# A change to a kernel

A Trainium2 kernel in raw Bass. Each change is traced through the code before it is run; then its result is given, and at the end why.

## The inputs

The reference program's inputs, by name, type and shape:

~~~text
x: float32 [8, 256, 256]
ctx_1024: float32 [8, 256, 256]
mask_BxS2_bf1: bool [8, 256]
mask_BxSxS2_bf1: bool [8, 256, 256]
L0_xattn_Wq: float32 [256, 256]
L0_xattn_Wk: float32 [256, 256]
L0_xattn_Wv: float32 [256, 256]
L0_xattn_Wo: float32 [256, 256]
L0_xattn_bo: float32 [256]
L0_ffn_Wq: float32 [256, 256]
L0_ffn_bq: float32 [256]
L0_ffn_Wk: float32 [256, 256]
L0_ffn_bk: float32 [256]
L0_ffn_Wv: float32 [256, 256]
L0_ffn_bv: float32 [256]
L0_ffn_Wo: float32 [256, 256]
L0_ffn_bo: float32 [256]
L0_ffn_router_w: float32 [256, 1]
L0_ffn_router_b: float32 [1]
L0_ffn_W1: float32 [4, 256, 1024]
L0_ffn_b1: float32 [4, 1024]
L0_ffn_W2: float32 [4, 1024, 256]
L0_ffn_b2: float32 [4, 256]
L0_ffn_ln1_g: float32 [256]
L0_ffn_ln1_b: float32 [256]
L0_ffn_ln2_g: float32 [256]
L0_ffn_ln2_b: float32 [256]
~~~

## The kernel

This version passes the check below. Parts that the changes do not touch are left out, as marked.

~~~python
import numpy as np
import concourse.bass as bass
from concourse import mybir
from contextlib import ExitStack
F32 = mybir.dt.float32
BF16 = mybir.dt.bfloat16
U8 = mybir.dt.uint8
I32 = mybir.dt.int32
ALU = mybir.AluOpType
ACT = mybir.ActivationFunctionType
AX = mybir.AxisListType
P = 128
BATCH, SEQ, E = 8, 256, 256
HEADS, HD = 16, 16
DFF, EXPERTS = 1024, 4
TT = SEQ // P
KC = E // P
GROUPS, GH = 4, 4
TERMS = 6
SHIFT_ROW = TERMS * HD
Q_LOADS = ((0, 0, 3), (3, 1, 2), (5, 2, 1))
K_LOADS = ((0, 0, 3), (3, 0, 2), (5, 0, 1))
STACK_LOADS = len(Q_LOADS) + len(K_LOADS)
HALF = HEADS // 2
SCALE = float(HD) ** -0.5
EPS = 1e-5
MASKED = 1e30
CREDIT = 2
ONE = 1
N_CONST = 9
# ... lines 31 to 36 stand in the diff
    ctx = ExitStack()
    with ctx:
        def sb(name, shape, dt=F32):
            return ctx.enter_context(nc.sbuf_tensor(name, shape, dt))
        def sem(name):
            return ctx.enter_context(nc.semaphore(name))
        def dram(name, shape, dt):
            return nc.dram_tensor(name, shape, dt, kind="Internal").ap()
        w_attn = sb("w_attn", [P, 8, KC, E])
# ... lines 46 to 48 left out
        bias_qk = sb("bias_qk", [P, 2, KC])
# ... lines 50 to 52 left out
        w1 = sb("w1", [P, EXPERTS, KC, DFF])
        w2 = sb("w2", [P, EXPERTS, MC, E])
        flat = w1[:, :, :, :].rearrange("p a b c -> p (a b c)")
        SLOT = TT * E
        def view(n, slots):
            return flat[:, n * SLOT:(n + slots) * SLOT]
        xb = view(0, 2).rearrange("p (s t e) -> p s t e", s=2, t=TT)
        cb = view(2, 2).rearrange("p (s t e) -> p s t e", s=2, t=TT)
        xT = view(4, 2).rearrange("p (s t e) -> p s t e", s=2, t=KC)
# ... lines 62 to 68 stand in the diff
        bias_all = sb("bias_all", [P, BATCH * TT, SEQ], BF16)
        seen = sb("seen", [P, BATCH * TT])
        nan_all = sb("nan_all", [P, BATCH * TT])
# ... lines 72 to 77 stand in the diff
        o_raw = sb("o_raw", [P, SEQ])
        rden = sb("rden", [P, TT, GH])
        o_norm = sb("o_norm", [P, TT, E])
        o_t = sb("o_t", [P, KC, SEQ])
        xres = sb("xres", [P, TT, E])
        resid = sb("resid", [P, TT, E])
        stats = sb("stats", [P, TT, 6])
# ... lines 85 to 90 left out
        route = sb("route", [P, 6, TILES])
        route_i = sb("route_i", [P, TILES], I32)
        onehot = sb("onehot", [P, EXPERTS, TILES])
        count_a = sb("count_a", [P, EXPERTS, TILES])
        count_b = sb("count_b", [P, EXPERTS, TILES])
        small = sb("small", [P, 6, EXPERTS])
        small_i = sb("small_i", [P, EXPERTS], I32)
        tile_no = sb("tile_no", [P, SORTED])
        tile_e = sb("tile_e", [P, 2, SORTED])
        expert_of = sb("expert_of", [P, SORTED], I32)
        token_of = sb("token_of", [P, SORTED], I32)
        bias_q_scaled = sb("bias_q_scaled", [P, KC])
        x2s = sb("x2s", [P, TT, E])
        iota = sb("iota", [P, P])
        token_no = sb("token_no", [P, TILES])
        near = sb("near", [P, 2, 4], I32)
        pick = sb("pick", [P, TILES, SORTED])
        b1_sb = v_all[:, :, :].rearrange("p t e -> p (t e)").rearrange("p (n f) -> p n f", n=EXPERTS)
        sel = probs[:, :, :, :].rearrange("p s h (b e) -> p (s h b) e", e=P)[:, 0:TILES, :]
# ... lines 110 to 113 left out
        xg_t = o_t[:, 0, :].rearrange("p (c t) -> p c t", c=KC)
        z_a, z_b = resid[:, 0, :], resid[:, 1, :]
        z_c = x2s[:, 0, :]
        z_out, x1g = o_norm[:, 0, :], o_norm[:, 1, :]
        bank = [ctx.enter_context(nc.psum_tensor(f"bank{i}", [P, 512], F32)) for i in range(8)]
# ... lines 119 to 132 left out
        s_nan = sem("nan_ready")
        s_stats, s_aggr, s_rstd, s_ln = sem("stats_done"), sem("aggr_done"), sem("rstd_done"), sem("ln_done")
        s_tx, s_tc = sem("x_transposed"), sem("ctx_transposed")
        s_xT, s_cT = sem("xT_ready"), sem("cT_ready")
        s_proj = {o: sem(f"{o}_projected") for o in "qkv"}
        s_full = {o: sem(f"{o}_full_ready") for o in "qk"}
        s_hi = {o: sem(f"{o}_hi_ready") for o in "qk"}
# ... lines 140 to 146 stand in the diff
        s_vones = sem("v_ones_ready")
        s_mm = sem("max_scores_ready")
        s_max = sem("max_taken")
        s_nt = sem("negmax_transposed")
        s_ntc = sem("negmax_t_ready")
        s_sc = sem("scores_ready")
        s_exp = sem("probs_ready")
# ... lines 154 to 157 left out
        s_on = sem("o_norm_ready")
# ... lines 159 to 165 left out
        s_end = sem("attention_batch_done")
# ... lines 167 to 172 left out
        s_sel, s_sum = sem("token_picks_ready"), sem("tokens_summed")
# ... lines 174 to 188 left out
        s_src = sem("src_staged")
        s_y1, s_y2 = sem("ln1_scaled"), sem("x2_ready")
        s_f1, s_f2 = sem("ln2_scaled"), sem("ln2_shifted")
        x_d, c_d, m_d, out_d = io["x"], io["ctx"], io["mask"], io["out"]
        OPS = {"q": 0, "k": 1}
        V = {n: vec[:, i, :] for i, n in enumerate(VECS)}
        block = ctx.enter_context(nc.Block())
        def tiles(b):
            return slice(b * TT, b * TT + TT) if isinstance(b, int) else bass.ds(b * TT, TT)
        def rows(b):
            return slice(b * SEQ, b * SEQ + SEQ) if isinstance(b, int) else bass.ds(b * SEQ, SEQ)
        def each_unit(eng, unit):
            for g in range(GROUPS):
                unit(0, g, 0, 0, True, True)
            with eng.Fori(0, BATCH // 2 - 1) as p:
# ... lines 204 to 210 left out
            return (b, g + 1, s) if g < 3 else (b + 1, 0, 1 - s)
        def is_last(b, g):
            return isinstance(b, int) and b == BATCH - 1 and g == GROUPS - 1
        def two_ahead(b, g, s, r):
            return (b, g + 2, s, r) if g < 2 else (b + 1, g - 2, 1 - s, r + s)
        @block.sync
        def _(sp):
# ... lines 218 to 237 stand in the diff
                    sp.dma_start(stack_q[HD * r:HD * (r + n), s, hs, :],
                                 q_dram[B, part:part + 1, :, hs, :].to_broadcast([n, HD, HALF, SEQ])).then_inc(s_stack[s][half], 16)
                for r, p0, n in K_LOADS:
                    sp.dma_start(stack_k[HD * r:HD * (r + n), s, hs, :],
                                 k_dram[B, p0:p0 + n, :, hs, :].rearrange("r d h k -> (r d) h k")).then_inc(s_stack[s][half], 16)
            def shift_row(U, g, s):
                sp.wait_ge(s_ntc, ONE + U + 1)
# ... lines 245 to 260 left out
            sp.dma_start(iota[:, :], io["iota"].partition_broadcast(P)).then_inc(s_const, 16)
            sp.dma_start(token_no[:, :], io["token_no"]).then_inc(s_const, 16)
            sp.dma_start(tile_no[:, :], io["tile_no"].partition_broadcast(P)).then_inc(s_const, 16)
            sp.dma_start(rb_sb[:, :], io["rb"].partition_broadcast(P)).then_inc(s_const, 16)
            sp.dma_start(pad_sb[:, :], io["pad"]).then_inc(s_const, 16)
            sp.dma_start(w_attn[:, 3:, :, :], io["w_attn"][3:].rearrange("n (c p) e -> p n c e", p=P)).then_inc(s_const, 16)
            for a in range(2):
                B0 = a * BATCH
                if a == 0:
                    def step(b, s):
                        sp.wait_ge(s_tx, b + 1)
                        load_x_in(b + 2, s)
# ... lines 273 to 279 stand in the diff
                        step(b, b)
# ... lines 281 to 303 stand in the diff
                    if not is_last(b, g):
# ... lines 305 to 313 stand in the diff
                        load_xres(b)
                    if a == 0 and g == 3 and not first:
                        store_x1(b - 1)
                    if a == 1 and g == 3 and not first:
                        store_x2(b - 1)
                    dst, src = (w2[:, r, 4 * s:4 * s + 4, :], io["w2"][r, 4 * s * P:4 * (s + 1) * P, :].rearrange("(c p) e -> p c e", p=P)) \
                        if a == 0 else (w1[:, r, s, :], io["w1"][r, s * P:(s + 1) * P, :])
                    if g == 2:
                        sp.dma_start(dst, src).then_inc(s_wts, 16)
                def store_x2(b):
                    sp.wait_ge(s_y2, b + 1)
                    sp.dma_start(x2_dram[rows(b), :].rearrange("(t p) e -> p t e", p=P), x2s[:, :, :]).then_inc(s_x2st, 16)
# ... lines 326 to 338 left out
        def _(pe):
            pe.sem_inc(s_nt, ONE)
            pe.sem_inc(s_ot, ONE)
            pe.sem_inc(s_t2, ONE)
            mm = nc.tensor.matmul
            pe.wait_ge(s_ident_in, 16)
            def turn(dst, src):
                for c in range(KC):
                    for t in range(TT):
                        last = nc.tensor.transpose(dst[:, c * SEQ + t * P:c * SEQ + (t + 1) * P], src[:, t, c * P:(c + 1) * P], ident[:, :])
                return last
            def project_t(dst, w, xt):
                for t in range(KC):
                    for c in range(KC):
                        last = mm(dst[:, t * SEQ:(t + 1) * SEQ], w_attn[:, w, c, t * P:(t + 1) * P], xt[:, c, :],
                                  start=(c == 0), stop=(c == KC - 1))
                return last
            def project(dst, w, xt):
                for t in range(TT):
                    for c in range(KC):
                        last = mm(dst[:, t * E:(t + 1) * E], xt[:, c, t * P:(t + 1) * P], w_attn[:, w, c, :],
                                  start=(c == 0), stop=(c == KC - 1))
                return last
            def turn_inputs(a, b, s, p):
                B = b + a * BATCH
                if a == 0:
                    pe.wait_ge(s_ln, ONE + B + 1)
                else:
                    pe.wait_ge(s_src, b + 1)
                pe.wait_ge(s_xT, ONE + B)
                turn(bank[s], xb[:, s, :, :]).then_inc(s_tx, 1)
# ... lines 370 to 385 left out
            def projections(a):
# ... lines 387 to 390 left out
                with pe.Fori(0, BATCH // 2 - 1) as p:
# ... lines 392 to 398 left out
            def max_scores(U, g, i, b, s, r, a):
# ... lines 400 to 404 left out
                for t in range(TT):
                    dst = bank[i % 2][:, t * SEQ:(t + 1) * SEQ]
                    last = mm(dst, stack_q[0:SHIFT_ROW, s, h, t * P:(t + 1) * P], stack_k[0:SHIFT_ROW, s, h, :],
                              start=True, stop=(a == 1))
                    if a == 0:
                        last = mm(dst, ident_bf[:, :], bias_all[:, b * TT + t, :], start=False, stop=True)
# ... lines 411 to 415 left out
            def scores(U, g, i, b, s, a):
# ... lines 417 to 420 left out
                for k in range(TT):
                    dst = bank[2 + i % 2][:, k * SEQ:(k + 1) * SEQ]
                    last = mm(dst, stack_k[0:SHIFT_ROW + 1, s, h, k * P:(k + 1) * P], stack_q[0:SHIFT_ROW + 1, s, h, :],
                              start=True, stop=(a == 1))
                    if a == 0:
                        for t in range(TT):
                            last = mm(dst[:, t * P:(t + 1) * P], bias_all[:, b * TT + t, k * P:(k + 1) * P], ident_bf[:, :],
                                      start=False, stop=(t == TT - 1))
                last.then_inc(s_sc, 1)
            def values(U, g):
# ... lines 431 to 433 left out
                for k in range(TT):
                    for i in range(GH):
                        last = mm(bank[4][32 * i:32 * i + 32, 0:SEQ], v_ones[:, k, GH * g + i, :],
                                  probs[:, g % 2, i, k * SEQ:(k + 1) * SEQ], start=(k == 0), stop=(k == TT - 1))
                last.then_inc(s_pv, 1)
            def turn_out(U):
                pe.wait_ge(s_oraw, ONE + U + 1)
                pe.wait_ge(s_on, ONE + U)
# ... lines 442 to 444 left out
            def turn_normalised(B):
                pe.wait_ge(s_on, ONE + 4 * (B + 1))
# ... lines 447 to 451 left out
            def attention(a):
                def unit(b, g, s, r, first, ahead):
# ... lines 454 to 456 left out
                    for i in range(GH):
# ... lines 458 to 462 left out
                        if i == 1:
                            if g == 1 and not first:
                                turn_normalised(B - 1)
                            if not (first and g == 0):
                                values(U - 1, (g - 1) % GROUPS)
                    if g == 1 and not first:
                        project_out(B - 1, a)
                    if not (first and g == 0):
# ... lines 471 to 473 left out
                        max_scores(4 * a * BATCH + g, g, i, 0, 0, 0, a)
                turn_max(4 * a * BATCH, 0)
                each_unit(pe, unit)
                B = (a + 1) * BATCH - 1
                values(4 * B + 3, 3)
                turn_out(4 * B + 3)
                turn_normalised(B)
# ... lines 481 to 487 stand in the diff
                pe.wait_ge(s_hi["k"], ONE + BATCH * (a + 1))
                if a == 0:
                    pe.wait_ge(s_bias, BATCH)
                    pe.wait_ge(s_const, 16 * N_CONST)
                    pe.wait_ge(s_ident, 1)
                attention(a)
            pe.wait_ge(s_end, ONE + 2 * BATCH)
            flat_oh = onehot[:, :, :].rearrange("p e t -> p (e t)")
            pe.wait_ge(s_oh, 1)
# ... lines 497 to 503 stand in the diff
            pe.wait_ge(s_wts, 16 * 2 * BATCH)
            def expert(j):
                return pe.value_load(expert_of[0:1, bass.ds(j, 1)], min_val=0, max_val=EXPERTS - 1)
            def turn_x(j):
                pe.wait_ge(s_xg, 16 * (j + 1))
                for c in range(KC):
                    last = nc.tensor.transpose(bank[7][:, c * P:(c + 1) * P], xg[:, c * P:(c + 1) * P], ident[:, :])
                last.then_inc(s_gx, 1)
            def first_layer(j):
                e = expert(j)
                pe.wait_ge(s_gxT, j + 1)
                for n in range(2):
                    for c in range(KC):
                        last = mm(bank[1 + n][:, :], xg_t[:, c, :], w1[:, e, c, n * 512:(n + 1) * 512],
                                  start=(c == 0), stop=(c == KC - 1))
# ... lines 519 to 536 left out
            with pe.Fori(0, SORTED - 1) as j:
# ... lines 538 to 541 left out
            turn_hidden(SORTED - 1)
            second_layer(SORTED - 1)
        @block.scalar
        def _(act):
            act.sem_inc(s_xT, ONE)
            act.sem_inc(s_cT, ONE)
            act.sem_inc(s_hi["q"], ONE)
            act.sem_inc(s_hi["k"], ONE)
            act.sem_inc(s_oraw, ONE)
            act.sem_inc(s_mid["q"], ONE)
            act.sem_inc(s_mid["k"], ONE)
            act.sem_inc(s_exp, CREDIT)
            act.sem_inc(s_pv, CREDIT)
            act.sem_inc(s_proj["v"], CREDIT)
            def copy_inputs(a, b, s):
                B = b + a * BATCH
                act.wait_ge(s_tx, B + 1)
                act.wait_ge(s_proj["v"], CREDIT + B - 1)
                nc.scalar.activation(xT[:, s, :, :].rearrange("p t e -> p (t e)"), bank[s][:, :], ACT.Copy).then_inc(s_xT, 1)
# ... lines 561 to 598 stand in the diff
                nc.scalar.activation(o_raw[:, :], bank[4][:, 0:SEQ], ACT.Copy).then_inc(s_oraw, 1)
            def copy_normalised(B):
                act.wait_ge(s_t2, ONE + B + 1)
                nc.scalar.activation(o_t[:, :, :].rearrange("p t e -> p (t e)"), bank[7][:, :], ACT.Copy).then_inc(s_oT, 1)
            def attention(a):
                def unit(b, g, s, r, first, ahead):
                    B = b + a * BATCH
                    U = 4 * B + g
                    act.wait_ge(s_pv, CREDIT + U - 1)
                    for i in range(GH):
                        act.wait_ge(s_sc, GH * U + i + 1)
                        nc.scalar.activation(probs[:, g % 2, i, :], bank[2 + i % 2][:, :], ACT.Exp).then_inc(s_exp, 1)
                        if i == 1 and g == 1 and not first:
                            copy_normalised(B - 1)
                        if i == 2 and not (first and g == 0):
                            read_out(U - 1)
                each_unit(act, unit)
                B = (a + 1) * BATCH - 1
                read_out(4 * B + 3)
                copy_normalised(B)
            for a in range(2):
                if a == 1:
# ... lines 621 to 626 stand in the diff
                nc.scalar.activation(xg_t, bank[7][:, 0:KC * P].rearrange("p (c t) -> p c t", c=KC), ACT.Copy).then_inc(s_gxT, 1)
            def relu(j):
                for n in range(2):
                    act.wait_ge(s_ht, 2 * j + n + 1)
                    nc.scalar.activation(hid_t[:, 4 * n:4 * n + 4, :], bank[3 + n][:, :].rearrange("p (m t) -> p m t", m=4), ACT.Relu).then_inc(s_hT, 1)
            copy_x(0)
            with act.Fori(0, SORTED - 1) as j:
                copy_x(j + 1)
                relu(j)
            relu(SORTED - 1)
        @block.gpsimd
        def _(pool):
            pool.sem_inc(s_rest["q"], ONE)
            pool.sem_inc(s_rest["k"], ONE)
            pool.sem_inc(s_lo["q"], ONE)
            pool.sem_inc(s_lo["k"], ONE)
            pool.memset(neg_half[:, :], -0.5).then_inc(s_ones, 1)
            def inverse_root(n):
# ... lines 645 to 661 stand in the diff
                                 v_all[:, tiles(b), hs].rearrange("p t (h d) -> p t h d", h=GH)).then_inc(s_vones, 1)
            pool.wait_ge(s_ones, 1)
            for a in range(2):
                if a == 0:
                    for b in range(2):
                        inverse_root(b)
                    pool.wait_ge(s_rstd, 2)
                    pool.memset(stack_k[SHIFT_ROW:SHIFT_ROW + 1, :, :, :], 1.0).then_inc(s_ones, 1)
# ... lines 670 to 681 stand in the diff
                    if a == 1:
                        pool.wait_ge(s_pv, CREDIT + 4 * BATCH)
                    spread_v(0, g)
                def residual(b):
                    pool.wait_ge(s_end, ONE + b + a * BATCH)
                    if a == 0:
                        pool.wait_ge(s_xres, 16 * (b + 1))
                        pool.wait_ge(s_x1st, ONE + 16 * b)
                        for t in range(TT):
                            i = pool.tensor_tensor(resid[:, t, :], xres[:, t, :], V["bo0"], ALU.add)
                    else:
# ... lines 693 to 703 stand in the diff
                    residual(b)
                if a == 1:
                    pool.wait_ge(s_x1st, ONE + 16 * BATCH)
                batch(0, True, False)
                with pool.Fori(1, BATCH - 1) as b:
# ... lines 709 to 714 stand in the diff
            def token(j):
                return token_of[:, j:j + 1]
            def waited(j):
                if not isinstance(j, int):
                    pool.sem_inc(s_held, 1)
            def gather_x(j, rows_of):
                if not (isinstance(j, int) and j == 0):
# ... lines 722 to 748 left out
            with pool.Fori(0, (SORTED - 3) // 2) as p:
                for s in range(2):
# ... lines 751 to 753 left out
                    inverse_root(3 * BATCH + j - 1)
                    gather_residuals(j, near[:, s, 1:2])
                    scatter_out(j - 1, near[:, s, 0:1])
            for j in range(SORTED - 2 - (SORTED - 3) % 2, SORTED):
                if j + 2 < SORTED:
                    gather_x(j + 2, token(j + 2))
                inverse_root(3 * BATCH + j - 1)
                gather_residuals(j, token(j))
                scatter_out(j - 1, token(j - 1))
            inverse_root(3 * BATCH + SORTED - 1)
            scatter_out(SORTED - 1, token(SORTED - 1))
            pool.wait_ge(s_zst, 16 * SORTED)
        @block.vector
        def _(dve):
            dve.sem_inc(s_v, ONE)
            dve.sem_inc(s_ntc, ONE)
            dve.sem_inc(s_on, ONE)
            dve.sem_inc(s_end, ONE)
            dve.sem_inc(s_ln, ONE)
            dve.sem_inc(s_yb, ONE)
            step = [0]
            def link(ins):
                step[0] += 1
                ins.then_inc(s_step, 1)
                dve.wait_ge(s_step, step[0])
            dve.wait_ge(s_ident_in, 16)
            def norm_stats(n, src, tiles):
                for t in range(tiles):
                    i = nc.vector.bn_stats(stats[:, t, :], src(t))
                i.then_inc(s_stats, 1)
            def norm_aggregate(n, tiles):
                dve.wait_ge(s_stats, n + 1)
                dve.sem_inc(s_gate, 1)
                for t in range(tiles):
# ... lines 788 to 790 left out
                nc.vector.tensor_scalar(var_eps[:, :], mv[:, :, 1], EPS, None, ALU.add).then_inc(s_vareps, 1)
            def norm_apply(n, src, dst, tiles):
                dve.wait_ge(s_rstd, n + 1)
                for t in range(tiles):
                    i = nc.vector.tensor_scalar(dst(t), src(t), mv[:, t, 0:1], rstd[:, t:t + 1], ALU.subtract, ALU.mult)
                i.then_inc(s_ln, 1)
            def layer_norm(n, src, dst, tiles=TT):
                norm_stats(n, src, tiles)
                norm_aggregate(n, tiles)
                norm_apply(n, src, dst, tiles)
            def take_v(a, b):
                B = b + a * BATCH
                dve.wait_ge(s_proj["v"], CREDIT + B + 1)
                for t in range(TT):
                    ps = bank[6][:, t * E:(t + 1) * E]
                    if a:
                        i = nc.vector.tensor_tensor(v_all[:, b * TT + t, :], ps, V["bv1"], ALU.add)
                    else:
                        i = nc.vector.tensor_copy(v_all[:, b * TT + t, :], ps)
                i.then_inc(s_v, 1)
            def norm_input(b, s, p):
                dve.wait_ge(s_xin[s], 16 * p + 16)
                layer_norm(b, lambda t: xb[:, s, t, :], lambda t: xb[:, s, t, :])
            def take_mask(b, s, p):
                dve.wait_ge(s_min[s], 16 * p + 16)
                nc.vector.tensor_reduce(seen[:, tiles(b)], mask_u8[:, s, :, :], AX.X, ALU.max)
                nc.vector.tensor_scalar(bias_all[:, tiles(b), :], mask_u8[:, s, :, :], MASKED, -MASKED, ALU.mult, ALU.add).then_inc(s_bias, 1)
            for b in range(2):
                norm_input(b, b, 0)
            link(nc.vector.tensor_copy(ident_bf[:, :], ident[:, :]))
            with dve.Fori(0, BATCH // 2 - 1) as p:
# ... lines 822 to 831 left out
            nc.vector.tensor_scalar(bias_q_scaled[:, :], bias_qk[:, 0, :], SCALE, None, ALU.mult).then_inc(s_ident, 1)
            dve.wait_ge(s_bias, BATCH)
            link(nc.vector.tensor_tensor(seen[:, :], seen[:, :], pad_sb[:, :], ALU.mult))
            link(nc.vector.reciprocal(nan_all[:, :], seen[:, :]))
            link(nc.vector.tensor_scalar(nan_all[:, :], nan_all[:, :], 0.0, None, ALU.mult))
# ... lines 837 to 847 left out
            def normalise(U, g, B):
# ... lines 849 to 854 left out
                for t in range(TT):
                    i = nc.vector.tensor_tensor(o_norm[:, t, GH * HD * g:GH * HD * (g + 1)].rearrange("p (h d) -> p h d", h=GH),
                                                o4[:, t, :, 0:HD], rden[:, t, :].unsqueeze(2).broadcast_to([P, GH, HD]), ALU.mult)
                i.then_inc(s_on, 1)
            def add_residual(B, b, a):
                dve.wait_ge(s_wo, B + 1)
                dve.wait_ge(s_res, B + 1)
                for t in range(TT):
                    ps = bank[7][:, t * E:(t + 1) * E]
                    if a == 0:
                        k = b * TT + t
                        k = slice(k, k + 1) if isinstance(b, int) else bass.ds(k, 1)
                        i = nc.vector.scalar_tensor_tensor(resid[:, t, :], ps, nan_all[:, k], resid[:, t, :], ALU.add, ALU.add)
                    else:
# ... lines 869 to 884 stand in the diff
                        k = nc.vector.tensor_tensor_reduce(resid[:, t, :], x2s[:, t, :], V["rw"], 1.0, 0.0,
                                                           ALU.mult, ALU.add, keys_b[:, t:t + 1])
                    k.then_inc(s_keys, 1)
# ... lines 888 to 893 stand in the diff
                    if i == 0:
                        add_residual(B, b, a)
                    if i == 1:
                        dve.wait_ge(s_x1, B + 1)
                        norm_stats(n, lambda t: resid[:, t, :], TT)
                    if i == 2:
                        norm_aggregate(n, TT)
                    if i == 3 and a == 1:
                        dve.wait_ge(s_x2st, ONE + 16 * b)
                        norm_apply(n, lambda t: resid[:, t, :], lambda t: x2s[:, t, :], TT)
                    if i == 3 and a == 0:
                        norm_apply(n, lambda t: resid[:, t, :], lambda t: x2s[:, t, :], TT)
                        dve.wait_ge(s_ln, ONE + BATCH + B + 1)
                        nc.vector.tensor_copy(src_all[:, tiles(b), :], x2s[:, :, :]).then_inc(s_end, 1)
                def unit(b, g, s, r, first, ahead):
                    B = b + a * BATCH
                    U = 4 * B + g
                    for i in range(GH):
# ... lines 912 to 915 left out
                        if g == 2 and not first:
                            end_step(i, B - 1, b - 1)
                        if a == 1 and g == 3 and not first:
                            end_batch(i, B - 1, b - 1)
                    if not (first and g == 0):
                        normalise(U - 1, (g - 1) % GROUPS, B - 1 if g == 0 else B)
                for g in range(2):
                    for i in range(GH):
                        max_head(4 * a * BATCH + g, g, i)
                copy_max(4 * a * BATCH)
# ... lines 926 to 931 stand in the diff
                    for i in range(4):
# ... lines 933 to 943 stand in the diff
                            stage_input(b + 2, s)
                            take_v(1, b)
                    for b in (BATCH - 2, BATCH - 1):
                        take_v(1, b)
                attention(a)
            def floor(dst, src, tmp, whole):
                link(nc.vector.tensor_copy(whole, src))
                link(nc.vector.tensor_copy(dst, whole))
                link(nc.vector.tensor_tensor(tmp, dst, src, ALU.is_gt))
                link(nc.vector.tensor_tensor(dst, dst, tmp, ALU.subtract))
            R = [route[:, i, :] for i in range(6)]
            dve.wait_ge(s_end, ONE + 2 * BATCH)
            link(nc.vector.tensor_scalar(R[0], keys[:, :], rb_sb[:, 0:1], None, ALU.add))
            floor(R[1], R[0], R[2], route_i[:, :])
            link(nc.vector.tensor_scalar(R[3], R[1], 1.0 / EXPERTS, None, ALU.mult))
            floor(R[4], R[3], R[2], route_i[:, :])
            link(nc.vector.tensor_scalar(R[4], R[4], -float(EXPERTS), None, ALU.mult))
            link(nc.vector.tensor_tensor(R[5], R[1], R[4], ALU.add))
            for e in range(EXPERTS - 1):
                link(nc.vector.tensor_scalar(onehot[:, e, :], R[5], float(e), None, ALU.is_equal))
            link(nc.vector.tensor_tensor(R[0], onehot[:, 0, :], onehot[:, 1, :], ALU.add))
            link(nc.vector.tensor_tensor(R[0], R[0], onehot[:, 2, :], ALU.add))
            nc.vector.tensor_scalar(onehot[:, EXPERTS - 1, :], R[0], -1.0, 1.0, ALU.mult, ALU.add).then_inc(s_oh, 1)
            dve.wait_ge(s_rank, 1)
            per_tile = bank[0][:, EXPERTS * TILES:2 * EXPERTS * TILES].rearrange("p (e t) -> p e t", e=EXPERTS)
            in_tile = bank[0][:, 0:EXPERTS * TILES].rearrange("p (e t) -> p e t", e=EXPERTS)
            link(nc.vector.tensor_copy(count_a[:, :, :], per_tile))
            src, dst, k = count_a, count_b, 1
            while k < TILES:
                nc.vector.tensor_copy(dst[:, :, 0:k], src[:, :, 0:k])
                link(nc.vector.tensor_tensor(dst[:, :, k:TILES], src[:, :, k:TILES], src[:, :, 0:TILES - k], ALU.add))
                src, dst, k = dst, src, 2 * k
            total = src[:, :, TILES - 1]
            S = [small[:, i, :] for i in range(6)]
            link(nc.vector.tensor_scalar(S[0], total, float(P - 1), 1.0 / P, ALU.add, ALU.mult))
            floor(S[1], S[0], S[2], small_i[:, :])
            link(nc.vector.memset(S[3], 0.0))
            for e in range(1, EXPERTS):
                link(nc.vector.tensor_tensor(S[3][:, e:e + 1], S[3][:, e - 1:e], S[1][:, e - 1:e], ALU.add))
            T0, T1 = tile_e[:, 0, :], tile_e[:, 1, :]
            link(nc.vector.tensor_scalar(T0, tile_no[:, :], S[3][:, 1:2], None, ALU.is_ge))
            for e in range(2, EXPERTS):
                link(nc.vector.tensor_scalar(T1, tile_no[:, :], S[3][:, e:e + 1], None, ALU.is_ge))
                link(nc.vector.tensor_tensor(T0, T0, T1, ALU.add))
            nc.vector.tensor_copy(expert_of[:, :], T0).then_inc(s_eof, 1)
            link(nc.vector.tensor_scalar(S[4], S[3], float(P), None, ALU.mult))
            link(nc.vector.tensor_tensor(dst[:, :, :], src[:, :, :], per_tile, ALU.subtract))
            link(nc.vector.tensor_tensor(dst[:, :, :], dst[:, :, :], in_tile, ALU.add))
            link(nc.vector.tensor_tensor(dst[:, :, :], dst[:, :, :], S[4].unsqueeze(2).broadcast_to([P, EXPERTS, TILES]), ALU.add))
            link(nc.vector.tensor_tensor(dst[:, :, :], dst[:, :, :], onehot[:, :, :], ALU.mult))
            link(nc.vector.tensor_tensor(R[0], dst[:, 0, :], dst[:, 1, :], ALU.add))
            link(nc.vector.tensor_tensor(R[1], dst[:, 2, :], dst[:, 3, :], ALU.add))
            link(nc.vector.tensor_tensor(R[2], R[0], R[1], ALU.add))
            link(nc.vector.tensor_scalar(R[3], R[2], 1.0 / P, None, ALU.mult))
# ... lines 998 to 1006 stand in the diff
            dve.wait_ge(s_eof, 1)
            dve.wait_ge(s_b1in, 16)
            def expert(j):
                return dve.value_load(expert_of[0:1, bass.ds(j, 1)], min_val=0, max_val=EXPERTS - 1)
            def add_b1(j):
                e = expert(j)
                for n in range(2):
                    dve.wait_ge(s_h, 2 * j + n + 1)
                    nc.vector.tensor_tensor(hid[:, n * 512:(n + 1) * 512], bank[1 + n][:, :], b1_sb[:, e, n * 512:(n + 1) * 512], ALU.add).then_inc(s_hb, 1)
            def end_tile(j):
                e = expert(j)
                dve.wait_ge(s_y, j + 1)
                nc.vector.tensor_tensor(z_a, bank[5][:, 0:E], vec[:, e + VECS.index("b2_0"), :], ALU.add).then_inc(s_yb, 1)
                dve.wait_ge(s_yb, ONE + j + 1)
                dve.wait_ge(s_xr, 16 * (j + 1))
                nc.vector.tensor_tensor(z_b, z_a, xr, ALU.add).then_inc(s_yr, 1)
                dve.wait_ge(s_yr, j + 1)
                layer_norm(3 * BATCH + j, lambda t: z_b, lambda t: z_a, 1)
                dve.wait_ge(s_ln, ONE + 3 * BATCH + j + 1)
                nc.vector.tensor_tensor(z_b, z_a, V["ln2g"], ALU.mult).then_inc(s_f1, 1)
                dve.wait_ge(s_f1, j + 1)
                nc.vector.tensor_tensor(z_c, z_b, V["ln2b"], ALU.add).then_inc(s_f2, 1)
# ... lines 1029 to 1032 left out
                nc.vector.tensor_tensor(z_out, z_c, x1g, ALU.add).then_inc(s_z, 1)
# ... lines 1034 to 1036 left out
            with dve.Fori(1, SORTED - 1) as j:
                add_b1(j + 1)
                end_tile(j)
            end_tile(SORTED - 1)
def kernel(**inputs):
    import concourse.bacc as bacc
    from concourse.bass_utils import run_bass_kernel_spmd
    I = {k: np.asarray(v) for k, v in inputs.items()}
# ... lines 1045 to 1055 left out
    bias_qk = np.stack([I[f + n].reshape(HEADS, HD).T.reshape(KC, P) for n in ("bq", "bk")])
    arrays = {
        "x": I["x"].reshape(BATCH * SEQ, E),
        "ctx": I["ctx_1024"].reshape(BATCH * SEQ, E),
        "mask": I["mask_BxSxS2_bf1"].reshape(BATCH * SEQ, SEQ).view(np.uint8),
        "pad": I["mask_BxS2_bf1"].view(np.uint8).reshape(BATCH * TT, P).T,
# ... lines 1062 to 1066 left out
        "tile_no": np.arange(SORTED, dtype=np.float32),
        "iota": np.arange(P, dtype=np.float32),
        "token_no": np.arange(BATCH * SEQ, dtype=np.float32).reshape(TILES, P).T - NO_TOKEN,
# ... lines 1070 to 1076 left out
    for name, a in arrays.items():
        a = np.ascontiguousarray(a)
        given[f"in_{name}"] = a
        io[name] = nc.dram_tensor(f"in_{name}", a.shape, mybir.dt.from_np(a.dtype), kind="ExternalInput").ap()
    io["out"] = nc.dram_tensor("out_x", (BATCH * SEQ, E), F32, kind="ExternalOutput").ap()
# ... lines 1082 to 1084 left out
~~~

## The check

Each version is built for the chip and then run in the instruction-level simulator with its race detector on. The run must end, and the outputs must be finite and agree with the reference within bounds. A version can fail by a data race, a semaphore race, a deadlock, NaN or inf, wrong values, a read of memory that it has not written, or a refusal by the build. The simulator fills memory that was never written with NaN and refuses most reads of bytes that still belong to an earlier tile. The race detector takes semaphore waits and drains, with what follows from them, as order. Queue order serves between TensorE's matmuls and transposes, except in the row-tile case below; on another engine it does not order a compute instruction's write after an earlier compute instruction's read, whatever the distance. It also counts as data races, when nothing orders them, two engines on one PSUM bank and 32-partition quadrant, reads included; two matmuls from different row tiles of one tiling mode into one bank and quadrant; and two Pool instructions in which different Q7 cores both read or both write the same 16 partitions, the cores being counted from each operand's start partition. A wait on an engine's compute instruction covers its earlier compute instructions. Most reads of SBUF or PSUM bytes last written under another tensor's name are refused, padding included.

## Change 1, to the kernel above

~~~diff
--- before.py
+++ after.py
@@ -31,6 +31,7 @@
 MC = DFF // P
 TILES = BATCH * TT
 SORTED = (BATCH * SEQ + EXPERTS * (P - 1)) // P
+PICKS = 4
 NO_TOKEN = 2 * BATCH * SEQ
 VECS = ("bo0", "bv1", "bo1", "ln1g", "ln1b", "ln2g", "ln2b", "rw", "b2_0", "b2_1", "b2_2", "b2_3")
 def build(nc, io):
@@ -62,7 +63,6 @@
         cT = view(6, 2).rearrange("p (s t e) -> p s t e", s=2, t=KC)
         full = view(8, 2).rearrange("p (s t e) -> p s t e", s=2, t=KC)
         rest = view(10, 2).rearrange("p (s t e) -> p s t e", s=2, t=KC)
-        parts = view(12, 3).bitcast(BF16).rearrange("p (o r t e) -> p o r t e", o=2, r=3, t=KC)
         mask_u8 = sb("mask_u8", [P, 2, TT, SEQ], U8)
         src_all = sb("src_all", [P, BATCH * TT, E])
         v_all = sb("v_all", [P, BATCH * TT, E])
@@ -72,6 +72,8 @@
         stack_q = sb("stack_q", [P, 2, HEADS, SEQ], BF16)
         stack_k = sb("stack_k", [P, 2, HEADS, SEQ], BF16)
         probs = sb("probs", [P, 2, GH, TT * SEQ])
+        parts = probs[:, :, :, :].rearrange("p s h c -> p (s h c)")[:, 0:6 * SLOT].bitcast(BF16).rearrange(
+            "p (s o r t e) -> p s o r t e", s=2, o=2, r=3, t=KC)
         v_ones = sb("v_ones", [P, TT, HEADS, 2 * HD])
         negmax = sb("negmax", [P, 2, GH * TT], BF16)
         negmax_t = sb("negmax_t", [GH * TT, P], BF16)
@@ -140,7 +142,7 @@
         s_rest = {o: sem(f"{o}_rest_ready") for o in "qk"}
         s_mid = {o: sem(f"{o}_mid_ready") for o in "qk"}
         s_lo = {o: sem(f"{o}_lo_ready") for o in "qk"}
-        s_stored = {o: sem(f"{o}_parts_stored") for o in "qk"}
+        s_stored = [{o: sem(f"{o}_parts_stored{s}") for o in "qk"} for s in range(2)]
         s_v = sem("v_ready")
         s_stack = [[sem(f"stack_loaded{s}{h}") for h in range(2)] for s in range(2)]
         s_row = sem("shift_row_loaded")
@@ -218,20 +220,21 @@
             sp.sem_inc(s_row, ONE)
             sp.sem_inc(s_x1st, ONE)
             sp.sem_inc(s_x2st, ONE)
-            sp.sem_inc(s_stored["q"], ONE)
-            sp.sem_inc(s_stored["k"], ONE)
+            for s in range(2):
+                for o in "qk":
+                    sp.sem_inc(s_stored[s][o], ONE)
             def load_x_in(b, s):
                 sp.dma_start(xb[:, s, :, :], x_d[rows(b), :].rearrange("(t p) e -> p t e", p=P)).then_inc(s_xin[s], 16)
             def load_ctx(b, s):
                 sp.dma_start(cb[:, s, :, :], c_d[rows(b), :].rearrange("(t p) e -> p t e", p=P)).then_inc(s_cin[s], 16)
             def load_mask(b, s):
                 sp.dma_start(mask_u8[:, s, :, :], m_d[rows(b), :].rearrange("(t p) e -> p t e", p=P)).then_inc(s_min[s], 16)
-            def store_parts(B):
+            def store_parts(B, s):
                 for o in "qk":
                     sp.wait_ge(s_mid[o], ONE + B + 1)
                     sp.wait_ge(s_lo[o], ONE + B + 1)
                     dst = (q_dram if o == "q" else k_dram)[B]
-                    sp.dma_start(dst.rearrange("r (t d) h k -> (d h) r t k", t=KC), parts[:, OPS[o], :, :, :]).then_inc(s_stored[o], 16)
+                    sp.dma_start(dst.rearrange("r (t d) h k -> (d h) r t k", t=KC), parts[:, s, OPS[o], :, :, :]).then_inc(s_stored[s][o], 16)
             def load_stack(B, s, half):
                 hs = slice(HALF * half, HALF * half + HALF)
                 for r, part, n in Q_LOADS:
@@ -273,7 +276,7 @@
                         sp.wait_ge(s_tc, b + 1)
                         load_ctx(b + 2, s)
                         if not (isinstance(b, int) and b == 0):
-                            store_parts(b - 1)
+                            store_parts(b - 1, 1 - s)
                         sp.wait_ge(s_bias, b + 1)
                         load_mask(b + 2, s)
                     for b in range(2):
@@ -281,23 +284,25 @@
                     with sp.Fori(1, BATCH // 2 - 1) as p:
                         for s in range(2):
                             step(2 * p + s, s)
-                    store_parts(BATCH - 3)
+                    store_parts(BATCH - 3, 1)
                 else:
-                    with sp.Fori(0, BATCH - 2) as b:
-                        store_parts(b + BATCH)
+                    with sp.Fori(0, BATCH // 2 - 1) as p:
+                        for s in range(2):
+                            store_parts(2 * p + s + BATCH, s)
                 for s in range(2):
                     for o in "qk":
-                        sp.wait_ge(s_stored[o], ONE + 16 * (B0 + s + 1))
+                        sp.wait_ge(s_stored[s][o], ONE + 16 * (B0 // 2 + 1))
                     for half in range(2):
                         load_stack(B0 + s, s, half)
-                    store_parts(B0 + BATCH - 2 + s)
+                    store_parts(B0 + BATCH - 2 + s, s)
                 if a == 0:
                     load_xres(0)
                 else:
-                    for o in "qk":
-                        sp.wait_ge(s_stored[o], ONE + 16 * 2 * BATCH)
                     sp.wait_ge(s_proj["v"], CREDIT + 2 * BATCH)
                 shift_row(4 * B0, 0, 0)
+                for s in range(2):
+                    for o in "qk":
+                        sp.wait_ge(s_stored[s][o], ONE + 16 * (a + 1) * BATCH // 2)
                 def unit(b, g, s, r, first, ahead):
                     B = b + B0
                     U = 4 * B + g
@@ -305,9 +310,6 @@
                         _, g1, s1 = one_ahead(b, g, s)
                         shift_row(U + 1, g1, s1)
                     if g < 2 and not isinstance(b, int):
-                        if g == 0:
-                            for o in "qk":
-                                sp.wait_ge(s_stored[o], ONE + 16 * (B + 2))
                         load_stack(B + 1, 1 - s, g)
                     if a == 0 and g == 1 and not first:
                         sp.wait_ge(s_res, B)
@@ -481,7 +483,7 @@
                 project_out(B, a)
             for a in range(2):
                 if a == 1:
-                    pe.wait_ge(s_end, ONE + BATCH)
+                    pe.wait_ge(s_on, ONE + 4 * BATCH)
                 projections(a)
                 pe.wait_ge(s_v, ONE + BATCH * (a + 1))
                 pe.wait_ge(s_hi["q"], ONE + BATCH * (a + 1))
@@ -497,7 +499,8 @@
             mm(bank[0][:, 0:EXPERTS * TILES], tri_ones[:, 0, :], flat_oh, start=True, stop=True)
             mm(bank[0][:, EXPERTS * TILES:2 * EXPERTS * TILES], tri_ones[:, 1, :], flat_oh, start=True, stop=True).then_inc(s_rank, 1)
             for t in range(TILES):
-                pe.wait_ge(s_sel, t + 1)
+                if t % PICKS == 0:
+                    pe.wait_ge(s_sel, t // PICKS + 1)
                 last = mm(bank[0][:, 0:SORTED], sel[:, t, :], pick[:, t, :], start=(t == 0), stop=(t == TILES - 1))
             last.then_inc(s_sum, 1)
             pe.wait_ge(s_eof, 1)
@@ -561,38 +564,38 @@
                 if a == 0:
                     act.wait_ge(s_tc, B + 1)
                     nc.scalar.activation(cT[:, s, :, :].rearrange("p t e -> p (t e)"), bank[2 + s][:, :], ACT.Copy).then_inc(s_cT, 1)
-            def first_parts(a, b):
+            def first_parts(a, b, s, p):
                 B = b + a * BATCH
                 for o in "qk":
                     act.wait_ge(s_proj[o], B + 1)
                     act.wait_ge(s_rest[o], ONE + B)
-                    act.wait_ge(s_stored[o], ONE + 16 * B)
+                    act.wait_ge(s_stored[s][o], ONE + 16 * (p + a * BATCH // 2))
                     for t in range(KC):
                         bias = bias_qk[:, OPS[o], t:t + 1] if a else 0.0
                         if a and o == "q":
                             bias = bias_q_scaled[:, t:t + 1]
                         ps = bank[4 + OPS[o]][:, t * SEQ:(t + 1) * SEQ]
                         f = nc.scalar.activation(full[:, OPS[o], t, :], ps, ACT.Identity, bias=bias, scale=SCALE if o == "q" else 1.0)
-                        hi = nc.scalar.activation(parts[:, OPS[o], 0, t, :], ps, ACT.Identity, bias=bias, scale=SCALE if o == "q" else 1.0)
+                        hi = nc.scalar.activation(parts[:, s, OPS[o], 0, t, :], ps, ACT.Identity, bias=bias, scale=SCALE if o == "q" else 1.0)
                     f.then_inc(s_full[o], 1)
                     hi.then_inc(s_hi[o], 1)
-            def second_parts(a, b):
+            def second_parts(a, b, s):
                 B = b + a * BATCH
                 for o in "qk":
                     act.wait_ge(s_rest[o], ONE + B + 1)
-                    nc.scalar.activation(parts[:, OPS[o], 1, :, :], rest[:, OPS[o], :, :], ACT.Copy).then_inc(s_mid[o], 1)
+                    nc.scalar.activation(parts[:, s, OPS[o], 1, :, :], rest[:, OPS[o], :, :], ACT.Copy).then_inc(s_mid[o], 1)
             def projections(a):
                 copy_inputs(a, 0, 0)
                 with act.Fori(0, BATCH // 2 - 1) as p:
                     for s in range(2):
                         b = 2 * p + s
                         copy_inputs(a, b + 1, 1 - s)
-                        first_parts(a, b)
-                        second_parts(a, b)
+                        first_parts(a, b, s, p)
+                        second_parts(a, b, s)
                 copy_inputs(a, BATCH - 1, 1)
-                for b in (BATCH - 2, BATCH - 1):
-                    first_parts(a, b)
-                    second_parts(a, b)
+                for s in range(2):
+                    first_parts(a, BATCH - 2 + s, s, BATCH // 2 - 1)
+                    second_parts(a, BATCH - 2 + s, s)
             def read_out(U):
                 act.wait_ge(s_pv, CREDIT + U + 1)
                 act.wait_ge(s_ot, ONE + U)
@@ -621,6 +624,9 @@
                     act.wait_ge(s_const, 16 * N_CONST)
                     act.wait_ge(s_ident, 1)
                 projections(a)
+                for s in range(2):
+                    for o in "qk":
+                        act.wait_ge(s_stored[s][o], ONE + 16 * (a + 1) * BATCH // 2)
                 attention(a)
             def copy_x(j):
                 act.wait_ge(s_gx, j + 1)
@@ -645,17 +651,17 @@
                 pool.wait_ge(s_vareps, n + 1)
                 pool.wait_ge(s_ln, ONE + n)
                 pool.tensor_tensor(rstd[:, :], var_eps[:, :], neg_half[:, :], ALU.pow).then_inc(s_rstd, 1)
-            def split(B):
+            def split(B, s):
                 for o in "qk":
                     n = OPS[o]
                     pool.wait_ge(s_full[o], B + 1)
                     pool.wait_ge(s_hi[o], ONE + B + 1)
                     pool.wait_ge(s_lo[o], ONE + B)
-                    pool.tensor_tensor(rest[:, n, :, :], full[:, n, :, :], parts[:, n, 0, :, :], ALU.subtract).then_inc(s_rest[o], 1)
+                    pool.tensor_tensor(rest[:, n, :, :], full[:, n, :, :], parts[:, s, n, 0, :, :], ALU.subtract).then_inc(s_rest[o], 1)
                 for o in "qk":
                     n = OPS[o]
                     pool.wait_ge(s_mid[o], ONE + B + 1)
-                    pool.tensor_tensor(parts[:, n, 2, :, :], rest[:, n, :, :], parts[:, n, 1, :, :], ALU.subtract).then_inc(s_lo[o], 1)
+                    pool.tensor_tensor(parts[:, s, n, 2, :, :], rest[:, n, :, :], parts[:, s, n, 1, :, :], ALU.subtract).then_inc(s_lo[o], 1)
             def spread_v(b, g):
                 hs = slice(GH * HD * g, GH * HD * (g + 1))
                 pool.tensor_copy(v_ones[:, :, GH * g:GH * g + GH, 0:HD],
@@ -670,12 +676,14 @@
                     pool.wait_ge(s_ones, 2)
                     pool.memset(v_ones[:, :, :, :], 1.0).then_inc(s_ones, 1)
                     pool.wait_ge(s_ones, 3)
-                with pool.Fori(0, BATCH - 2) as b:
-                    if a == 0:
-                        inverse_root(b + 2)
-                    split(b + a * BATCH)
-                for b in (BATCH - 2, BATCH - 1):
-                    split(b + a * BATCH)
+                with pool.Fori(0, BATCH // 2 - 1) as p:
+                    for s in range(2):
+                        b = 2 * p + s
+                        if a == 0:
+                            inverse_root(b + 2)
+                        split(b + a * BATCH, s)
+                for s in range(2):
+                    split(BATCH - 2 + s + a * BATCH, s)
                 pool.wait_ge(s_v, ONE + BATCH * (a + 1))
                 pool.wait_ge(s_const, 16 * N_CONST)
                 for g in range(GROUPS):
@@ -693,11 +701,22 @@
                         for t in range(TT):
                             i = pool.tensor_tensor(resid[:, t, :], src_all[:, b * TT + t, :], V["bo1"], ALU.add)
                     i.then_inc(s_res, 1)
+                def scale_shift(b):
+                    pool.wait_ge(s_ln, ONE + 2 * BATCH + b + 1)
+                    for t in range(TT):
+                        k = pool.tensor_tensor(x2s[:, t, :], x2s[:, t, :], V["ln1g"], ALU.mult)
+                    k.then_inc(s_y1, 1)
+                    pool.wait_ge(s_y1, b + 1)
+                    for t in range(TT):
+                        k = pool.tensor_tensor(x2s[:, t, :], x2s[:, t, :], V["ln1b"], ALU.add)
+                    k.then_inc(s_y2, 1)
                 def batch(b, first, last):
                     B = b + a * BATCH
                     for g in range(GROUPS):
                         if g == 2 and not first:
                             inverse_root(BATCH + B - 1)
+                        if a == 1 and g == 3 and not first:
+                            scale_shift(b - 1)
                         if not last:
                             pool.wait_ge(s_pv, CREDIT + 4 * B + g + 1)
                             spread_v(b + 1, g)
@@ -709,6 +728,8 @@
                     batch(b, False, False)
                 batch(BATCH - 1, False, True)
                 inverse_root(BATCH + (a + 1) * BATCH - 1)
+                if a == 1:
+                    scale_shift(BATCH - 1)
             def gather(dst, src, rows_of):
                 return pool.indirect_dma_start(dst, None, src, bass.IndirectOffsetOnAxis(rows_of, 0),
                                                bounds_check=BATCH * SEQ - 1, oob_is_err=False)
@@ -869,16 +890,6 @@
                         i = nc.vector.tensor_tensor(resid[:, t, :], ps, resid[:, t, :], ALU.add)
                 i.then_inc(s_x1, 1)
             def end_batch(i, B, b):
-                if i == 0:
-                    dve.wait_ge(s_ln, ONE + BATCH + B + 1)
-                    for t in range(TT):
-                        k = nc.vector.tensor_tensor(x2s[:, t, :], x2s[:, t, :], V["ln1g"], ALU.mult)
-                    k.then_inc(s_y1, 1)
-                if i == 1:
-                    dve.wait_ge(s_y1, b + 1)
-                    for t in range(TT):
-                        k = nc.vector.tensor_tensor(x2s[:, t, :], x2s[:, t, :], V["ln1b"], ALU.add)
-                    k.then_inc(s_y2, 1)
                 if i == 2:
                     dve.wait_ge(s_y2, b + 1)
                     for t in range(TT):
@@ -888,6 +899,9 @@
                 if i == 3:
                     dve.wait_ge(s_keys, b + 1)
                     nc.vector.tensor_copy(keys[:, tiles(b)], keys_b[:, :]).then_inc(s_end, 1)
+            def stage_input(b, s):
+                dve.wait_ge(s_tx, BATCH + b - 1)
+                nc.vector.tensor_copy(xb[:, s, :, :], src_all[:, tiles(b), :]).then_inc(s_src, 1)
             def attention(a):
                 def end_step(i, B, b):
                     n = BATCH + B
@@ -926,6 +940,9 @@
                 each_unit(dve, unit)
                 B = (a + 1) * BATCH - 1
                 normalise(4 * B + 3, 3, B)
+                if a == 0:
+                    for b in range(2):
+                        stage_input(b, b)
                 for i in range(4):
                     end_step(i, B, BATCH - 1)
                 if a == 1:
@@ -933,11 +950,6 @@
                         end_batch(i, B, BATCH - 1)
             for a in range(2):
                 if a == 1:
-                    def stage_input(b, s):
-                        dve.wait_ge(s_tx, BATCH + b - 1)
-                        nc.vector.tensor_copy(xb[:, s, :, :], src_all[:, tiles(b), :]).then_inc(s_src, 1)
-                    for b in range(2):
-                        stage_input(b, b)
                     with dve.Fori(0, BATCH // 2 - 1) as p:
                         for s in range(2):
                             b = 2 * p + s
@@ -998,9 +1010,12 @@
             floor(R[4], R[3], R[5], route_i[:, :])
             link(nc.vector.tensor_scalar(R[3], R[4], -float(P), None, ALU.mult))
             link(nc.vector.tensor_tensor(R[5], R[2], R[3], ALU.add))
-            for t in range(TILES):
-                nc.vector.tensor_scalar(sel[:, t, :], iota[:, :], R[5][:, t:t + 1], None, ALU.is_equal)
-                nc.vector.tensor_scalar(pick[:, t, :], tile_no[:, :], R[4][:, t:t + 1], token_no[:, t:t + 1], ALU.is_equal, ALU.mult).then_inc(s_sel, 1)
+            link(nc.vector.tensor_tensor(pick[:, :, :], tile_no[:, :].unsqueeze(1).broadcast_to([P, TILES, SORTED]),
+                                         R[4].unsqueeze(2).broadcast_to([P, TILES, SORTED]), ALU.is_equal))
+            nc.vector.tensor_tensor(pick[:, :, :], pick[:, :, :], token_no[:, :].unsqueeze(2).broadcast_to([P, TILES, SORTED]), ALU.mult)
+            for t in range(0, TILES, PICKS):
+                nc.vector.tensor_tensor(sel[:, t:t + PICKS, :], iota[:, :].unsqueeze(1).broadcast_to([P, PICKS, P]),
+                                        R[5][:, t:t + PICKS].unsqueeze(2).broadcast_to([P, PICKS, P]), ALU.is_equal).then_inc(s_sel, 1)
             dve.wait_ge(s_sum, 1)
             link(nc.vector.tensor_scalar(T1, bank[0][:, 0:SORTED], float(NO_TOKEN), None, ALU.add))
             nc.vector.tensor_copy(token_of[:, :], T1).then_inc(s_ids, 1)
~~~

### Trace

1. Hunks, in order.
- `PICKS = 4`, a Python constant.
- `parts` leaves w1's slots 12 to 14 for the first 6*SLOT words of `probs`, and gains a slot dimension s.
- `s_stored` becomes four semaphores, [slot][q/k], each seeded with ONE.
- SP: `store_parts(B, s)`; new waits before `load_stack`; the a=1 store loop is rolled by pairs; both slots are waited for after the first `shift_row`; the waits inside `unit` go.
- PE: before projections(1), `s_end` becomes `s_on >= ONE + 4*BATCH`; `s_sel` is waited once per four tiles.
- ACT: slots in first_parts and second_parts; an `s_stored` wait before attention.
- Pool: slots in split; new `scale_shift` on x2s with s_y1 and s_y2.
- DVE: x2s scaling removed; `stage_input(0)` and `(1)` moved before the last a=0 `end_step`; `pick` and `sel` built by broadcast tensor_tensor.

2. Shape of `parts`. SLOT = 2*256 = 512, so 6*SLOT = 3072 fp32 = 6144 bf16, and 2*2*3*2*256 = 6144. `probs` holds 2*4*512 = 4096 words per partition. The view fits, is contiguous, and carries the name `probs`, so the other-name rule does not apply. SBUF does not grow.

3. Are the slot counts right? first_parts waits `ONE + 16 * (p + a * BATCH // 2)`. For a=0, p=0 that is 1, the seed. For p=1 (b=2, slot 0) it is 17, the store of batch 0. For a=1, p=3 it is 1+16*7 = 113, seven earlier stores in that slot. SP at a=0: step(1,1) stores batch 0 in slot 0; step(2,0) stores 1 in slot 1; step(5,1) stores 4 in slot 0; then `store_parts(BATCH - 3, 1)` stores 5 in slot 1. The tail stores 6 and 7 in slots 0 and 1. At a=1, `2 * p + s + BATCH` covers 8 to 13 and the tail 14 and 15. Every slot agrees with its writer.
One slot never has two stores in flight, because the next one's s_mid follows first_parts's wait. No partial count of 16 can therefore be made up by another DMA.

4. Does `load_stack` read q_dram too early? The first two loads wait `ONE + 16*(B0//2 + 1)`: 17 for a=0 and 81 for a=1, the store of batch B0+s. Inside `unit` the wait is gone, but SP first waits `ONE + 16*(a+1)*BATCH//2`, 65 or 129, on both slots and both operands. That covers all eight stores of the half.

5. Could Exp overwrite `parts` before its readers finish? ACT waits the same 65 or 129 between projections and attention. The store waited for s_lo, whose Pool write follows Pool's reads of `parts[..., 0]` and `[..., 1]`, and for s_mid. All writers and readers are covered. These stores depend on projections and Pool, not on ACT's attention, and SP issues them before its `shift_row(4 * B0, 0, 0)`. No cycle forms.

6. The reverse at a=1: first_parts writes `probs` bytes that `values` read. ACT waits `s_proj[o] >= B+1` with B=8, raised by a PE matmul issued after values(31). PE completes in program order, so those reads are over. Pool writes its third part only after s_mid.

7. Removed `s_stored` wait before the a=1 w1 loads. Those loads overwrite xb, xT, full and rest. The kept `s_proj["v"]` wait covers PE's reads; the new 129 wait, placed before `unit`, covers the last Pool reads of full and rest through s_lo. ACT's read of rest is covered by s_mid.

8. PE now enters projections(1) before end_step(7). Which PSUM is touched? `turn` writes banks 0 and 1; first_parts reads banks 4 and 5, take_v bank 6. add_residual reads bank 7. `s_on >= 33` is normalise(31), after every DVE read of scores and of o4 in DVE's queue. PE has waited for ACT's bank 4 read through s_oraw. The destinations at 370 to 398 are left out, but their consumers name banks 0, 1, 4, 5 and 6. Bank 7 is next written in attention(1), reached only after `s_v >= ONE + 16`; take_v stands behind end_step(7) on DVE.

9. Moved `stage_input`. For b=0 it waits s_tx >= 7, so batch 6 has left slot 0; b=1 waits 8. src_all batches 0 and 1 were written by the same engine. DVE's pipeline does not order a read after such a write, so a semaphore is needed. add_residual waits s_res, and Pool's residual waited `s_end >= ONE + b`, which proves those copies done.
The last one, stage_input(7), reads what end_step(7) copied. It waits s_tx >= 14, PE's turn of index 5, which needed s_src >= 6, from a DVE instruction later than that copy. This chain replaces the old one through `s_end`.

10. `scale_shift`. For b=0 Pool waits s_ln >= 18; a=1's first norm has n=16 and raises s_ln to ONE+17 = 18. The add waits s_y1 >= 1, so the in-place chain is ordered; both steps use all partitions from 0, giving the same Q7 core split. Operands are SBUF only, legal for Pool. The removed `s_ln` wait also guarded DVE's scratch write to resid after norm_apply read it. Now `dve.wait_ge(s_y2, b + 1)` reaches the same point through Pool. norm_apply's next write to x2s follows s_x2st and s_keys.

11. Can Pool and DVE now deadlock? DVE blocks at g=3, i=2 on s_y2. Before scale_shift Pool waits `s_pv >= CREDIT + 4*B + 3`, that is values(4B+2), which PE issues in unit 4B+3 at i=1. That needs unit 4B+2's Exps. turn_out(4B+1), in PE unit 4B+2, needs normalise(4B), at the end of DVE unit 4B+1. Neither needs DVE past i=2 of unit 4B+3. Lines 454 to 462 and 912 to 915 are left out; the printed waits show no return edge. residual(b) comes after scale_shift(b-1), matching s_end. At the end inverse_root(23) precedes scale_shift(7), as norm_apply requires.

12. `pick` and `sel`. The first op is linked, so the in-place multiply reads finished data. TILES=16 gives four s_sel increments, and PE waits 1, 2, 3, 4 at t=0, 4, 8, 12. A wait on sel covers the earlier multiply. Values equal the old is_equal and mult; R[4] and R[5] are linked before use. The zero-step broadcasts resemble normalise's, two SBUF inputs start at partition 0, and iota, tile_no and token_no were already DVE operands. Bank 0's DVE reads through `per_tile` and `in_tile` precede the first s_sel.

13. Weighing: no printed line yields a fault. The riskiest access is `parts` inside `probs`, closed by ACT's `s_stored` waits one way and `s_proj` the other; next is PE's earlier start, closed by s_on and s_v. What remains is the left-out PE and DVE lines. The version is expected to pass.

Verdict before the run: it passes the check (chance of passing: 85 in 100).

### Result

The version passed the check.

## Why change 1 passed

A near version failed with a semaphore race:

~~~text
SemaphoreRace: Activation (I-3650) waits for semaphore $137 q_parts_stored >= 33, which can be met by SP (I-88) (incremented it to 33) and also by SP (I-123) (incremented it to 49): on hardware the wait may pass after either.
~~~

From that version to this one (the hunks that bear on the fault; 5 others are left out):

~~~diff
--- before.py
+++ after.py
@@ -27,5 +27,4 @@
 MASKED = 1e30
 CREDIT = 2
-STORED = 17
 ONE = 1
 N_CONST = 9
@@ -144,5 +143,5 @@
         s_mid = {o: sem(f"{o}_mid_ready") for o in "qk"}
         s_lo = {o: sem(f"{o}_lo_ready") for o in "qk"}
-        s_stored = {o: sem(f"{o}_parts_stored") for o in "qk"}
+        s_stored = [{o: sem(f"{o}_parts_stored{s}") for o in "qk"} for s in range(2)]
         s_v = sem("v_ready")
         s_stack = [[sem(f"stack_loaded{s}{h}") for h in range(2)] for s in range(2)]
@@ -222,6 +221,7 @@
             sp.sem_inc(s_x1st, ONE)
             sp.sem_inc(s_x2st, ONE)
-            sp.sem_inc(s_stored["q"], STORED)
-            sp.sem_inc(s_stored["k"], STORED)
+            for s in range(2):
+                for o in "qk":
+                    sp.sem_inc(s_stored[s][o], ONE)
             def load_x_in(b, s):
                 sp.dma_start(xb[:, s, :, :], x_d[rows(b), :].rearrange("(t p) e -> p t e", p=P)).then_inc(s_xin[s], 16)
@@ -235,5 +235,5 @@
                     sp.wait_ge(s_lo[o], ONE + B + 1)
                     dst = (q_dram if o == "q" else k_dram)[B]
-                    sp.dma_start(dst.rearrange("r (t d) h k -> (d h) r t k", t=KC), parts[:, s, OPS[o], :, :, :]).then_inc(s_stored[o], 16)
+                    sp.dma_start(dst.rearrange("r (t d) h k -> (d h) r t k", t=KC), parts[:, s, OPS[o], :, :, :]).then_inc(s_stored[s][o], 16)
             def load_stack(B, s, half):
                 hs = slice(HALF * half, HALF * half + HALF)
@@ -567,10 +565,10 @@
                     act.wait_ge(s_tc, B + 1)
                     nc.scalar.activation(cT[:, s, :, :].rearrange("p t e -> p (t e)"), bank[2 + s][:, :], ACT.Copy).then_inc(s_cT, 1)
-            def first_parts(a, b, s):
+            def first_parts(a, b, s, p):
                 B = b + a * BATCH
                 for o in "qk":
                     act.wait_ge(s_proj[o], B + 1)
                     act.wait_ge(s_rest[o], ONE + B)
-                    act.wait_ge(s_stored[o], STORED + 16 * (B - 1))
+                    act.wait_ge(s_stored[s][o], ONE + 16 * (p + a * BATCH // 2))
                     for t in range(KC):
                         bias = bias_qk[:, OPS[o], t:t + 1] if a else 0.0
~~~

The easiest break was `first_parts`: from batch 2 on it rewrites a `parts` slot that an earlier store may still be reading. The keeping line is `act.wait_ge(s_stored[s][o], ONE + 16 * (p + a * BATCH // 2))`, with `store_parts` incrementing the same slot's `s_stored[s][o]`.

The near version kept one semaphore per operand, seeded with `STORED` = 17. Its wait `STORED + 16 * (B - 1)` is 33 at B = 2, the value in the message. SP I-88 takes the count to 33 and SP I-123 to 49, so they are likely the stores of batches 0 and 1. Batch 1's store reads the other slot, and nothing makes it wait for batch 0's to finish. Both can be in flight, and parts of both can make up the count while slot 0 is still being read.

The rule comes from the message and from the Trainium skill's page "DMA: Bandwidth & Descriptors": two DMAs in flight on one semaphore can satisfy a wait for the earlier one's count before the earlier has landed, so where a wait counts only the earlier of them, each in-flight slot needs its own.

Here batch 2 waits for 17 on slot 0. The slot's next store needs `s_mid` of batch 2, raised only after that wait, so one store alone can supply the count.

On a chip. No chip run of this version is shown, and a pass in the simulator leaves that open.

The trace in hindsight. The forecast was right. Step 3 decided it: it asked whether one slot can have two stores in flight and closed that with `s_mid` following the wait in `first_parts`. The near version had that order too, but lacked the semaphore per slot that makes it enough. Recounted, its 17, 113 and batch-to-slot pairs hold, as do 81, 65 and 129 in step 4 and s_on 33 in step 8.



Steps 8 and 11 rested partly on left-out PE and DVE lines, as the trace says. The pass settles for the simulator that PE's earlier start brings no bank conflict there and that the Pool and DVE waits do not deadlock.

To carry over. When a buffer filled by one engine and stored by DMA goes from one slot to two, check whether two stores can now be in flight on one semaphore, and count each slot's stores on a semaphore of its own.
